# A change to a kernel

A Trainium2 kernel in raw Bass for eight cores. Each change is traced through the code before it is run; then its result is given, and at the end why.

## The inputs

From the reference program:

~~~python
kernel_name = 'mk_xattn_ffn_d4_seqx_r8_05b3f1'
~~~

The reference program's inputs, by name, type and shape, before any split over the cores:

~~~text
x: float32 [4, 256, 256]
ctx_2048: float32 [4, 256, 256]
itok_BxS_0_1023: int32 [4, 256]
itok_BxS_13_99985: int32 [4, 256]
mask_BxS2_bk0: bool [4, 256]
L0_ffn_w1: float32 [704, 256]
L0_ffn_w2: float32 [256, 704]
L0_ffn_w3: float32 [704, 256]
L1_ffn_router_w: float32 [8, 256]
L1_ffn_w1: float32 [8, 352, 256]
L1_ffn_w2: float32 [8, 256, 176]
L2_xattn_W_kvc: float32 [256, 64]
L2_xattn_W_dq: float32 [256, 96]
L2_xattn_W_uq: float32 [96, 2048]
L2_xattn_W_qr: float32 [96, 1024]
L2_xattn_W_uk: float32 [64, 2048]
L2_xattn_W_kr: float32 [64, 64]
L2_xattn_W_uv: float32 [64, 2048]
L2_xattn_W_o: float32 [2048, 256]
L2_ffn_gate_weight: float32 [32, 256]
L2_ffn_gate_up_proj: float32 [32, 192, 256]
L2_ffn_down_proj: float32 [32, 256, 96]
L3_ffn_Wq: float32 [256, 256]
L3_ffn_Wk: float32 [256, 256]
L3_ffn_Wv: float32 [256, 256]
L3_ffn_Wo: float32 [256, 256]
L3_ffn_w_ln1: float32 [256]
L3_ffn_w_ln2: float32 [256]
L3_ffn_Wr: float32 [8, 256]
L3_ffn_Wg: float32 [8, 512, 256]
L3_ffn_Wu: float32 [8, 512, 256]
L3_ffn_Wd: float32 [8, 256, 512]
~~~

## The kernel

This version passes the check below. Parts that the changes do not touch are left out, as marked.

~~~python
from contextlib import ExitStack
import numpy as np
import concourse.bass as bass
from concourse import mybir
F32 = mybir.dt.float32
BF16 = mybir.dt.bfloat16
F32R = mybir.dt.float32r
I32 = mybir.dt.int32
U8 = mybir.dt.uint8
ALU = mybir.AluOpType
ACT = mybir.ActivationFunctionType
AX = mybir.AxisListType
NCORES = 8
P = 128
B, S, D = 4, 256, 256
T = S
NT = T // P
KD = D // P
# ... lines 19 to 29 left out
SCALE2 = 1.0 / float(np.sqrt(HD2 + R2))
H3, HD3 = 16, 16
HP3 = 32
SCALE3 = 1.0 / float(np.sqrt(HD3))
VOCAB, E_TOK = 12500, 4
PAIRS = H2 // 2
QUADS = NT * H2 // 4
# ... lines 37 to 78 left out
FIRST_FILLS = (("own", 0, 4), ("rope", 0, 7), ("own", 1, 5), ("own", 2, 2), ("own", 3, 3), ("rope", 1, 6))
# ... lines 80 to 94 left out
        self.eng, self.sem, self.n = eng, sem, 0
# ... lines 96 to 100 left out
def build(nc, a, out):
    ctx = ExitStack()
    with ctx:
        def sb(name, shape, dt=F32):
            return ctx.enter_context(nc.sbuf_tensor(name, shape, dt))
        sems = {}
        def sem(name):
            if name not in sems:
                sems[name] = ctx.enter_context(nc.semaphore(name))
            return sems[name]
        def arena(name, size, whole_dt=F32):
            whole = sb(name, [P, size // 4], whole_dt)
            end = [0]
            def piece(shape, dt=whole_dt, at=None):
                n = int(np.prod(shape[1:])) * mybir.dt.size(dt) // 4
# ... lines 116 to 124 left out
        ps = ctx.enter_context(nc.psum_tensor("ps", [P, 8, 512], F32))
# ... lines 126 to 144 left out
        ctxTf = ctxT[:, :, :].rearrange("p k s -> p (k s)")
        ctx_sb = sb("ctx_sb", [P, KD, D])
        big = arena("big", 64 * 1024)
        w1T, w3T = (big([P, KD * F0]) for _ in range(2))
        w2T = big([FC0, NC0 * D])
        w1q, w3q = (big([P, KD, F0], BF16) for _ in range(2))
        w2q = big([FC0, NC0, D], BF16)
        WuqT, WukT, WuvT = big([P, H2, QC]), big([P, H2, KVC]), big([P, H2, KVC])
        Wo2 = big([P, H2, D])
        Wqr = big([QC, H2, R2])
        qs = [[big([P, 2, S], at=0 if j == 0 and p == 0 else None) for p in range(2)] for j in range(4)]
        E = [big([P, 4, S]) for _ in range(4)]
        ET = [big([P, 8, P]) for _ in range(2)]
        oT = [big([P, 8, P]) for _ in range(NT)]
        Wq3, Wk3 = (big([P, KD, H3 * HP3]) for _ in range(2))
        Wv3 = big([P, KD, D])
        Wo3 = big([P, QUADS3, D])
        wln1, wln2 = big([P, D]), big([P, D])
        v3 = big([P, NT, H3, HP3], at=0)
        kept_sg, kept_u = big([P, KEPT, T], at=16 * 1024), big([P, KEPT, T])
        rounded = arena("rounded", 41 * 1024, F32R)
        h_hi, h_lo = ([rounded([P, 2 * T]) for _ in range(2)] for _ in range(2))
        down_hi, down_lo = ([rounded([P, D]) for _ in range(DOWN_SLOTS)] for _ in range(2))
        gate_hi, gate_lo = ([rounded([P, 2 * D]) for _ in range(GATE_SLOTS)] for _ in range(2))
        absolute = rounded([P, NC0 * D], at=0)
        q_hi, q_lo = rounded([P, 4, 2, S], at=0), rounded([P, 4, 2, S])
        small = arena("small", 16 * 1024)
        xq, xqT = small([P, NT, D], BF16), small([P, KD, T], BF16)
        ctxq = small([P, KD, S], BF16)
        ctxqf = ctxq.rearrange("p k s -> p (k s)")
        sg0, h0_first = small([P, 2, F0H]), small([P, 2, F0H])
        hq = [small([P, F0], BF16) for _ in range(NT)]
        hqT = [small([FC0, NC0, P], BF16) for _ in range(NT)]
        E1, ET1 = small([P, NT, S], at=0), small([P, NT, S])
        sg4, h4 = ([small([P, T], at=0 if j == 0 and n == 0 else None) for j in range(2)] for n in range(2))
# ... lines 180 to 186 stand in the diff
        early = len(units)
        units += [raw[:, 2 * j:2 * j + 2, :].rearrange("p r n -> p (r n)") for j in range(RAW // 2)]
        before_attn3 = len(units)
        units += [big([P, UNIT], at=16 * 1024 if j == 0 else None) for j in range(4)]
        gu4_hi = [rounded([P, KD, 512], at=0 if j == 0 else None) for j in range(SPLIT4)]
        gu4_lo = [rounded([P, KD, 512]) for _ in range(SPLIT4)]
        owner = sb("owner", [P, 32], BF16)
        owners1 = sb("owners1", [P, MOES["moe1"]["E"], REST1], BF16)
        cw_parts = sb("cw_parts", [P, NT, P], BF16)
        cwT, cwT3 = sb("cwT", [P, T], BF16), sb("cwT3", [P, T], BF16)
        amc, amx = (sb(n, [P, NT * KD]) for n in ("amc", "amx"))
        ds, qs8 = (sb(n, [P, 2, NT * KD]) for n in ("ds", "qs8"))
        dsx, dsw, qsx, qsw = ds[:, 0, :], ds[:, 1, :], qs8[:, 0, :], qs8[:, 1, :]
        amc_top, amc_diag = sb("amc_top", [4, 1]), sb("amc_diag", [4, 4])
        sxw = sb("sxw", [P, NT, KD, 2])
        wsum, wmean, wscale = (sb(n, [P, 3]) for n in ("wsum", "wmean", "wscale"))
        amr, deq, qsc, gsc, usc = (sb(n, [P, NT]) for n in ("amr", "deq", "qsc", "gsc", "usc"))
        amh, qsh, dqh = (sb(n, [P, NT]) for n in ("amh", "qsh", "dqh"))
        mask_words = sb("mask_words", [P, S // 4], I32)
        mask_all = mask_words[:, :].bitcast(U8)
        maskneg = sb("maskneg", [1, S], BF16)
        valid = sb("valid", [P, 1])
        mx1, es1, rs1 = (sb(n, [P, NT]) for n in ("mx1", "es1", "rs1"))
        logit, left = (sb(n, [P, NT, 48]) for n in ("logit", "left"))
        top, pick = (sb(n, [P, NT, 8]) for n in ("top", "pick"))
        rt = sb("rt", [P, NT])
        prob_ps, rest_ps = (ps[:, 7, at:at + 64].rearrange("p (t e) -> p t e", t=NT) for at in (64, 128))
        renorm_ps, sums_ps, out_ps = (ps[:, 7, at:at + NT * 8].rearrange("p (t e) -> p t e", t=NT) for at in (192, 224, 256))
        going_on = sb("going_on", [P, NT * 8])
        inv_ps = ps[:, 7, 288:288 + NT]
        prob, cw = sb("prob", [P, NT, 32]), sb("cw", [P, NT, 32])
        router1, router2, router4 = sb("router1", [P, KD, 8]), sb("router2", [P, KD, 32]), sb("router4", [P, KD, E4])
        tok, seg = sb("tok", [P, NT], I32), sb("seg", [P, NT], I32)
        tge = sb("tge", [P, E_TOK, NT])
        segf, segl = sb("segf", [P, NT]), sb("segl", [P, NT])
        Wkvc, Wdq, Wkr = sb("Wkvc", [P, KD, KVC]), sb("Wdq", [P, KD, QC]), sb("Wkr", [KVC, R2])
        absorbed = arena("absorbed", 12 * 1024)
        Aq, Aqr = absorbed([QC, H2, P]), absorbed([QC, H2, R2])
        owners2 = absorbed([P, 32, MOES["moe2"]["F"]], BF16, at=0)
        Ak, Akr = sb("Ak", [KVC, P]), sb("Akr", [KVC, P])
        Bo = sb("Bo", [P, H2 // 2, D])
        h0 = (h0_first, Bo[:, H2 // 4:, :].rearrange("p j d -> p (j d)")[:, 0:F0].rearrange("p (a b) -> p a b", a=2))
        ctx_scaled = Bo[:, 0:2, :].rearrange("p j d -> p (j d)")
        h0f = [h.rearrange("p a b -> p (a b)") for h in h0]
        kvT = sb("kvT", [KVC, S])
        kvc = sb("kvc", [P, KD, KVC])
        KT, KT_sin = sb("KT", [P, S]), tmp[:, 0:S]
        KT_hi, KT_lo = sb("KT_hi", [P, S], F32R), sb("KT_lo", [P, S], F32R)
        qcT = sb("qcT", [QC, S])
        qcos, qsin, kidx = (sb(n, [P, S]) for n in ("qcos", "qsin", "kidx"))
        kcos, ksin = xl[:, 0, :], xl[:, 1, :]
        out01 = sb("out01", [P, NT, S], BF16)
        out01t = tmp[:, S:2 * S]
        nmx, esum, ersum = (sb(n, [P, 2, 4]) for n in ("nmx", "esum", "ersum"))
        def quad_scores(i):
            b = 2 * (i % 2)
# ... lines 243 to 248 stand in the diff
        def gate_parts(name, w):
            g = w[:, 0:D].rearrange("p (k f) -> p k f", k=KD)
            return (g,) if MOES[name]["same"] else (g, w[:, D:2 * D].rearrange("p (k f) -> p k f", k=KD))
        def gate_width(n):
            return chunk_width(n) - D
        def weights_row(name):
            return cwT3 if name == "moe3" else cwT
        def owners(name, c):
            if name == "moe3":
                return owner[:, c // 2:c // 2 + 1].to_broadcast([P, P])
            if name == "moe1" and c < MOES["moe1"]["E"]:
                return owner[:, c:c + 1].to_broadcast([P, P])
            if name == "moe1":
                return owners1[:, :, :].rearrange("p e f -> p (e f)")[:, (c - MOES["moe1"]["E"]) * P:][:, 0:P]
            return owners2.rearrange("p e f -> p (e f)")[:, c * P:(c + 1) * P]
        def turned_cw(name):
            return bank16(CWT_BANK[name])[:, 2 * T:3 * T]
        def weighed(name, c):
            return ps[:, CB_BANKS[c // 2 % 3], c % 2 * T:(c % 2 + 1) * T]
        def residual(name, t):
            if name in ("attn1", "moe1"):
                return ps[:, 4 * (1 - t), 0:D]
            return ps[:, 7, t * D:(t + 1) * D]
        def cw_part(j, experts, n):
            return cw_parts[:, 0:n, 32 * j:32 * j + experts]
        def unit_parts(u):
            w = units[u % len(units)]
            return (w[:, 0:KD * 512].rearrange("p (k f) -> p k f", k=KD),
                    w[:, KD * 512:UNIT].rearrange("p (j d) -> p j d", j=2))
        block = ctx.enter_context(nc.Block())
        @block.sync
        def _(sp):
            def load(dst, name, sm):
                sp.dma_start(dst, a[name]).then_inc(sem(sm), 16)
            load(x[:, :, :], "x", "x_loaded")
            load(ctxT[:, :, :], "ctxT", "ctxT_loaded")
            load(ident16[:, :], "ident16", "consts_loaded")
            load(ident[:, :], "ident", "consts_loaded")
            load(w1T[:, :], "w1T", "w0_loaded0")
            load(w3T[:, :], "w3T", "w0_loaded1")
            load(w2T[:, :], "w2T", "w0_loaded2")
            sp.dma_start(mask_words[:, :], a["mask"].partition_broadcast(P).rearrange("p o t -> p (o t)")
                         ).then_inc(sem("mask_loaded"), 16)
            load(ctx_sb[:, :, :], "ctx", "ctx_loaded")
            load(tok[:, :], "tok", "tokens_loaded")
            load(seg[:, :], "seg", "tokens_loaded")
            load(WuqT, "WuqT", "query_loaded")
            load(WukT, "WukT", "query_loaded")
            for dst, n in ((WuvT, "WuvT"), (Wqr, "Wqr"), (Wkvc[:, :, :], "Wkvc"),
                           (Wdq[:, :, :], "Wdq"), (Wkr[:, :], "Wkr"), (qcos[:, :], "qcos"), (qsin[:, :], "qsin"),
                           (kcos, "kcos"), (ksin, "ksin"), (kidx[:, :], "kidx"), (Wo2, "Wo2")):
                load(dst, n, "attn2_loaded")
# ... lines 301 to 308 stand in the diff
                    sp.wait_ge(sem("down_split"), n - RAW + 1)
                sp.dma_start(raw[:, n % RAW, 0:chunk_width(n)], a[f"{name}_w"][c]).then_inc(sem(f"raw{n % RAW}_loaded"), 16)
            for n in range(LOADED_FIRST):
                load_chunk(n)
# ... lines 313 to 320 stand in the diff
                load_chunk(n)
            for u in range(UNITS):
                if u == 0:
                    sp.wait_ge(sem("attn2_y_ready"), QUADS)
                elif u == early:
                    sp.wait_ge(sem("down_split"), CHUNKS)
                elif u == before_attn3:
                    sp.wait_ge(sem("attn_o_done"), QUADS + QUADS3)
                elif u >= len(units):
                    sp.wait_ge(sem("down_done"), CHUNKS + u - len(units) + 1)
                sp.dma_start(units[u % len(units)], a["moe4_w"][u]).then_inc(sem(f"unit{u % len(units)}_loaded"), 16)
            sp.wait_ge(sem("out_ready"), 1)
            sp.dma_start(out, xn[:, 0, :]).then_inc(sem("stored"), 16)
            sp.wait_ge(sem("stored"), 16)
        @block.gpsimd
        def _(pool):
            G = nc.gpsimd
            def inverse_root(name, to=rstd, n=NT):
                pool.wait_ge(sem("var_ready"), NORM[name] + 1)
                G.tensor_tensor(to[:, 0:n], rtmp[:, 0:n], neghalf[:, 0:n], ALU.pow).then_inc(sem("rstd_ready"), 1)
            def low_gate(n):
                width = gate_width(n)
                pool.wait_ge(sem("gate_hi_made"), n + 1)
                G.tensor_tensor(gate_lo[n % GATE_SLOTS][:, 0:width], raw[:, n % RAW, 0:width],
                                gate_hi[n % GATE_SLOTS][:, 0:width].bitcast(F32), ALU.subtract).then_inc(sem("gate_split"), 1)
            def low_down(n):
                pool.wait_ge(sem("down_hi_made"), n + 1)
                G.tensor_tensor(down_lo[n % DOWN_SLOTS], raw[:, n % RAW, gate_width(n):chunk_width(n)],
                                down_hi[n % DOWN_SLOTS].bitcast(F32), ALU.subtract).then_inc(sem("down_split"), 1)
            def first_low(n):
                for k in range(n, n + GATE_SLOTS):
                    low_gate(k)
                low_down(n)
            def low_parts(name, stop):
                m = MOES[name]
                for n in range(m["first"], m["first"] + m["N"]):
# ... lines 357 to 381 left out
            for n, (_, j, _) in enumerate(ACT_FILLS):
                pool.wait_ge(sem("q_own_saved"), n + 1)
                q1 = qs[j][0][KVC:P, :, :]
                G.tensor_tensor(q1, q1, qcos[KVC:P, :].unsqueeze(1).to_broadcast([P - KVC, 2, S]), ALU.mult
# ... lines 386 to 414 left out
        def _(act):
# ... lines 416 to 451 left out
            def absolute_sum(j):
                rows, n = ws[j].shape
# ... lines 454 to 456 left out
                A.activation(absolute[0:rows, 0:n], ws[j], ACT.Abs, accum_out=wsum[0:rows, j:j + 1]).then_inc(sem("wsum_ready"), 1)
            def to_whole(j):
                rows = ws[j].shape[0]
                A.activation(ws[j], ws[j], ACT.Identity, bias=rounding[0:rows, 0:1], scale=wscale[0:rows, j:j + 1]
# ... lines 461 to 499 left out
            for t in range(NT):
                act.wait_ge(sem("Aq_ready"), t + 1)
                some = slice(t * H2 // 2, (t + 1) * H2 // 2)
# ... lines 503 to 552 left out
            def query_hi(g):
                for hp in (2 * g, 2 * g + 1):
                    act.wait_ge(sem("q2_ready"), hp + 1)
                    if hp >= 4:
                        act.wait_ge(sem("attn_s_ready"), NT * (hp - 4) // 2 + NT)
                    A.copy(q_hi[:, hp % 4, :, :], qs[hp % 4][0]).then_inc(sem("q2_hi_ready"), 1)
            def move_turned2(p):
# ... lines 560 to 562 left out
                half = slice(1, 2) if p >= SHARE_FROM else slice(0, 2)
                A.copy(ET[p % 2][:, 4 * half.start:8, :].rearrange("p j t -> p (j t)"),
# ... lines 565 to 574 left out
            for i in range(QUADS + 3):
                if SHARE_FROM <= i - 2 < QUADS:
                    move_turned2(i - 2)
                if i < QUADS:
                    act.wait_ge(sem("attn_max_ready"), i + 1)
                    for h in range(4):
                        score = head_scores(i, h)
# ... lines 582 to 585 left out
                    move_turned2(i - 2)
                p = i - 3
                if 0 <= p < QUADS:
                    g, tt = p // 2, p % 2
                    act.wait_ge(sem("attn_o_done"), p + 1)
                    A.copy(oT[tt][:, 2 * g:2 * g + 2, :].rearrange("p j t -> p (j t)"), ps[:, 6, tt * T:(tt + 1) * T]
                           ).then_inc(sem("attn2_oT_ready"), 1)
                if i in (0, 2, 4):
                    query_hi(i // 2 + 1)
                if QUADS <= i + 1 < QUADS + GATE_SLOTS:
                    if i + 1 == QUADS:
                        act.wait_ge(sem("attn_s_ready"), QUADS)
                    high_gate(MOES["moe2"]["first"] + i + 1 - QUADS)
            m2 = MOES["moe2"]
            high_down(m2["first"])
            act.wait_ge(sem("q_filled"), len(ALL_FILLS))
            A.copy(owners2, owner[:, :].unsqueeze(2).to_broadcast([P, 32, MOES["moe2"]["F"]])).then_inc(sem("owners2_made"), 1)
            save_x("moe2")
            move_xnT("moe2")
            split_xT("moe2")
            route_exp("moe2", 32)
            moe_silu("moe2")
            save_x("moe3")
            split_xT("moe3")
            moe_silu("moe3")
            def high_part4(u):
                act.wait_ge(sem(f"unit{u % len(units)}_loaded"), 16 * (u // len(units) + 1))
                if u >= SPLIT4:
                    act.wait_ge(sem("gu_ready"), CHUNKS + u - SPLIT4 + 1)
                A.copy(gu4_hi[u % SPLIT4], unit_parts(u)[0]).then_inc(sem("gu4_hi_made"), 1)
            act.wait_ge(sem("down_done"), CHUNKS)
            high_part4(0)
            high_part4(1)
            save_x("ln3", 1)
            A.copy(xl[:, 0, :], ps[:, 0, 0:D]).then_inc(sem("xl_saved"), 1)
            move_xnT("attn3")
# ... lines 622 to 628 stand in the diff
                if p >= 2:
                    act.wait_ge(sem("attn3_y_ready"), p - 1)
                A.copy(o3T[p % 2], ps[:, 6, 0:P]).then_inc(sem("attn3_oT_ready"), 1)
            move_keys(0)
            high_part4(2)
            move_keys(1)
            high_part4(3)
            def exp3(i):
                act.wait_ge(sem("attn_max_ready"), QUADS + i + 1)
                for h in range(4):
                    hh = 4 * i + h
                    score = head_scores(i, h)
                    ins = A.activation(score, score, ACT.Exp, bias=nmx[:, i % 2, h:h + 1], scale=-1.0,
                                       accum_out=es3[:, hh:hh + 1])
                ins.then_inc(sem("attn_e_ready"), 1)
            def move_turned3(p):
                act.wait_ge(sem("attn_e_turned"), QUADS + p + 1)
                if p >= 2:
                    act.wait_ge(sem("attn_o_done"), QUADS + p - 1)
                A.copy(ET[p % 2][:, 4:8, :].rearrange("p j t -> p (j t)"), ps[:, 5, :]).then_inc(sem("attn_et_act"), 1)
            exp3(0)
            exp3(1)
            move_keys(2)
            move_keys(3)
            for p in range(QUADS3):
                if p >= 2:
                    move_o3(p - 2)
                if p + 1 == QUADS3 - 1:
                    exp3(p + 1)
                move_turned3(p)
                if 2 <= p + 1 < QUADS3 - 1:
                    exp3(p + 1)
            move_o3(QUADS3 - 2)
            move_o3(QUADS3 - 1)
            act.wait_ge(sem("xn_ready"), XN_ALL["moe4"])
            A.copy(xl[:, 0, :], ps[:, 7, 0:D]).then_inc(sem("xl_saved"), 1)
# ... lines 665 to 682 left out
        def _(pe):
# ... lines 684 to 690 left out
            def idle_products(name):
                bank, n = IDLE[name]
                for _ in range(n):
# ... lines 694 to 933 left out
            for i in range(QUADS + 4):
                if i < QUADS:
# ... lines 936 to 940 left out
                    for h in range(4):
                        o = head_scores(i, h)
# ... lines 943 to 947 left out
                    ins.then_inc(sem("attn_s_ready"), 1)
# ... lines 949 to 951 left out
                if 0 <= p < QUADS:
# ... lines 953 to 959 left out
                    for h in range(4):
                        for c in range(KD):
                            j = (h % 2) * KD + c
                            ins = pe.transpose(ps[:, 4 + h // 2, j * P:(j + 1) * P], E[p % 4][:, h, c * P:(c + 1) * P],
                                               ident[:, :])
                    ins.then_inc(sem("attn_e_turned"), 1)
                p = i - 3
                if 0 <= p < QUADS:
                    tt = p % 2
                    pe.wait_ge(sem("attn_et_act"), p + 1)
                    if p >= SHARE_FROM:
                        pe.wait_ge(sem("attn2_et_dve"), p - SHARE_FROM + 1)
                    if p >= 1:
                        pe.wait_ge(sem("attn2_oT_ready"), p)
                    turned = ET[tt].rearrange("p (h c) t -> p h c t", c=KD)
                    for e in range(2):
                        o = ps[e * KVC:(e + 1) * KVC, 6, tt * T:(tt + 1) * T].rearrange("p (j t) -> p j t", t=P)
                        for c in range(KD):
                            ins = pe.matmul(o, kvc[:, c, :], turned[:, e::2, c, :], start=(c == 0), stop=(c == KD - 1))
                    ins.then_inc(sem("attn_o_done"), 1)
                if i == Y_FROM:
                    pe.wait_ge(sem("q_fill_read"), len(DVE_FILLS))
                    residual_first(x, NT)
                for p in range(i - 3) if i == Y_FROM else range(i - 4, i - 3):
                    if i >= Y_FROM and p < QUADS:
                        tt = p % 2
                        pe.wait_ge(sem("attn2_oT_ready"), p + 1)
                        for k in (p // 2 * 2, p // 2 * 2 + 1):
                            ins = pe.matmul(ps[:, 7, tt * D:(tt + 1) * D], oT[tt][:, k, :], Bo[:, k, :], start=False,
                                            stop=False, skip_group_check=True)
                        ins.then_inc(sem("attn2_y_ready"), 1)
            idle_products("moe2")
            turn_xn("moe2")
            router("moe2", router2, 32)
            moe_matmuls("moe2")
# ... lines 995 to 1001 stand in the diff
            pe.wait_ge(sem("x_saved"), SAVED["ln3"] + 1)
            def queries_keys(i):
                if i >= 2:
                    pe.wait_ge(sem("attn3_k_moved"), i - 1)
                rows = slice(i * P, (i + 1) * P)
                bank = 6 + i % 2
                for o, w, tokens in ((ps[:, bank, 0:P], Wq3, P), (ps[:, bank, P:P + S], Wk3, S)):
                    for k in range(KD):
                        ins = pe.matmul(o, w[:, k, rows], xnT[:, k, 0:tokens], start=(k == 0), stop=(k == KD - 1))
                ins.then_inc(sem("attn3_qk_ready"), 1)
            queries_keys(0)
            queries_keys(1)
            pe.wait_ge(sem("xl_saved"), 1)
# ... lines 1015 to 1026 stand in the diff
                        ins = pe.matmul(ps[:, 4, t * D:(t + 1) * D], xnT[:, k, t * P:(t + 1) * P], Wv3[:, k, :],
                                        start=(k == 0), stop=(k == KD - 1))
                ins.then_inc(sem("attn3_v_ready"), 1)
            def turn_probs3(p):
                pe.wait_ge(sem("attn3_p_ready"), p + 1)
                if p == 0:
                    pe.wait_ge(sem("attn3_v_moved"), 1)
                else:
                    pe.wait_ge(sem("attn_et_act"), QUADS + p)
                    pe.wait_ge(sem("attn3_et_dve"), p)
                for h in range(4):
                    for c in range(KD):
                        j = (h % 2) * KD + c
                        ins = pe.transpose(ps[:, 4 + h // 2, j * P:(j + 1) * P], E[p % 4][:, h, c * P:(c + 1) * P], ident[:, :])
                ins.then_inc(sem("attn_e_turned"), 1)
            def outputs3(p):
                pe.wait_ge(sem("attn_et_act"), QUADS + p + 1)
                pe.wait_ge(sem("attn3_et_dve"), p + 1)
                if p == 0:
                    pe.wait_ge(sem("attn3_k_moved"), QUADS3)
                    residual_first(xl, 1)
                else:
# ... lines 1049 to 1055 stand in the diff
                pe.wait_ge(sem("attn3_oT_ready"), p + 1)
                pe.matmul(ps[:, 7, 0:D], o3T[p % 2], Wo3[:, p, :], start=False, stop=False, skip_group_check=True
                          ).then_inc(sem("attn3_y_ready"), 1)
            scores3(0)
            scores3(1)
            values3()
            queries_keys(2)
            queries_keys(3)
            for i in range(2, QUADS3 + 2):
                turn_probs3(i - 2)
                if i < QUADS3:
                    scores3(i)
                    outputs3(i - 2)
                if 3 <= i <= QUADS3:
                    project3(i - 3)
            for p in range(QUADS3 - 2, QUADS3):
                outputs3(p)
                project3(p)
            idle_products("moe4")
            turn_xn("moe4", 1)
            router("moe4", router4, E4, 1)
            def gate_up4(u):
                if u >= SLOT_BANKS4:
                    pe.wait_ge(sem("h4_made"), u - SLOT_BANKS4 + 1)
                pe.wait_ge(sem("gu4_split"), u + 1)
                passes = [(v, w, k) for v, w in ((x_hi, gu4_hi), (x_lo, gu4_hi), (x_hi, gu4_lo)) for k in range(KD)]
                for i, (v, w, k) in enumerate(passes):
                    ins = pe.matmul(ps[:, u % SLOT_BANKS4, :], v[:, k, 0:P], w[u % SPLIT4][:, k, :], start=(i == 0),
                                    stop=(i == len(passes) - 1))
                ins.then_inc(sem("gu_ready"), 1)
            def turn_h4(u):
                pe.wait_ge(sem("h4_made"), u + 1)
                if u >= 2:
                    pe.wait_ge(sem("moe4_hT_ready"), u - 1)
                for j in range(2):
                    ins = pe.transpose(ps[:, 3 + u % 2, j * P:(j + 1) * P], h4[u % 2][:, j * P:(j + 1) * P], ident[:, :])
                ins.then_inc(sem("moe4_h_turned"), 1)
            def down4(u):
                _, d = unit_parts(u)
# ... lines 1095 to 1113 left out
        def _(dve):
            ch = Chain(dve, sem("dve_steps"))
            V = nc.vector
            def norm_stats(name, src, square=False, tiles=range(NT)):
# ... lines 1118 to 1123 left out
                some = slice(tiles.start, tiles.stop)
# ... lines 1125 to 1150 left out
            def split_xT(name, tiles=NT):
                some = slice(0, tiles * P)
# ... lines 1153 to 1160 left out
            def round_fp8(dst, v, scratch):
# ... lines 1162 to 1167 left out
                return V.tensor_tensor(dst, v, scratch, ALU.subtract)
            def groups(v):
                return v.rearrange("p (g n) -> p g n", n=P)
            def spread(v):
                return v.unsqueeze(2).to_broadcast([P, NT * KD, P])
# ... lines 1173 to 1203 left out
            ch.do(V.tensor_tensor(sxw[:, :, :, :], dsx.rearrange("p (t k) -> p t k", k=KD).unsqueeze(3).to_broadcast([P, NT, KD, 2]),
                                  dsw.rearrange("p (k n) -> p k n", k=KD).unsqueeze(1).to_broadcast([P, NT, KD, 2]), ALU.mult))
# ... lines 1206 to 1246 left out
            V.tensor_copy(owners1[:, :, :], owner[:, 0:MOES["moe1"]["E"]].unsqueeze(2).to_broadcast([P, MOES["moe1"]["E"], REST1])
# ... lines 1248 to 1259 left out
            for t in range(NT):
                b = 4 * (1 - t)
                one = slice(t, t + 1)
# ... lines 1263 to 1333 left out
            def normed_cw(name, E_, miss, n):
# ... lines 1335 to 1341 left out
                spread_rt = inv_ps[:, 0:n].unsqueeze(2).to_broadcast([P, n, E_])
# ... lines 1343 to 1358 left out
            def route_top2(name, n=NT):
# ... lines 1360 to 1370 left out
                V.tensor_tensor(prob[:, 0:n, 0:E_], lg, top[:, 0:n, 0:1].to_broadcast([P, n, E_]), ALU.subtract
# ... lines 1372 to 1376 left out
            def route_threshold(name):
# ... lines 1378 to 1385 left out
                V.tensor_tensor(prob[:, :, :], lg, rt[:, :].unsqueeze(2).to_broadcast([P, NT, E_]), ALU.subtract
# ... lines 1387 to 1393 left out
                spread_rt = inv_ps.unsqueeze(2).to_broadcast([P, NT, E_])
# ... lines 1395 to 1404 left out
                ch.do(V.tensor_tensor(renorm_ps, top[:, :, :], inv_ps.unsqueeze(2).to_broadcast([P, NT, 8]), ALU.mult))
# ... lines 1406 to 1415 left out
            def moe_hidden(name):
                m = MOES[name]
                for i in range(pairs(name)):
                    n, some = PAIRED[name] + i, min(2, m["N"] - 2 * i)
                    prod = ps[:, CB_BANKS[i % 3], 0:some * T]
                    kept = slice(2 * i % KEPT, 2 * i % KEPT + some)
# ... lines 1422 to 1454 left out
            def masked(i, left_out, scale):
                for h in range(4):
                    score = head_scores(i, h)
# ... lines 1458 to 1463 left out
            def read_rope(j, bank, hps):
                for hp in hps:
                    if hp >= 4:
                        dve.wait_ge(sem("q2_ready"), hp - 3)
                    for h in range(2):
                        rows = slice(h * R2, (h + 1) * R2)
                        ins = V.tensor_tensor(qs[hp % 4][1][KVC:P, h, :], ps[rows, bank, hp % 2 * S:(hp % 2 + 1) * S],
                                              qsin[rows, :], ALU.mult)
# ... lines 1472 to 1475 left out
            def read_fill2(f):
                kind, j, bank = f
                dve.wait_ge(sem("q_filled"), ALL_FILLS.index(f) + 1)
                if kind == "own":
                    if j >= 4:
                        dve.wait_ge(sem("q2_split"), j - 3)
                    ins = V.tensor_tensor(qs[j % 4][0], ps[:, bank, :].rearrange("p (h s) -> p h s", s=S),
                                          qcos[:, :].unsqueeze(1).to_broadcast([P, 2, S]), ALU.mult)
# ... lines 1484 to 1493 left out
            own0, rope0, own1, _, _, rope1 = FIRST_FILLS
# ... lines 1495 to 1508 left out
            for i in range(QUADS + 2):
                if i < QUADS:
                    dve.wait_ge(sem("attn_s_ready"), i + 1)
                    masked(i, out01[:, i % 2, :], SCALE2)
                p = i - 1
                if 0 <= p < QUADS:
                    dve.wait_ge(sem("attn_e_ready"), p + 1)
                    ch.do(V.reciprocal(ersum[:, p % 2, :], esum[:, p % 2, :]))
                    ch.sync()
                    if p >= 4:
                        dve.wait_ge(sem("attn_e_turned"), p - 3)
                    V.tensor_tensor(E[p % 4], quad_scores(p), ersum[:, p % 2, :].unsqueeze(2).to_broadcast([P, 4, S]), ALU.mult
                                    ).then_inc(sem("attn2_p_ready"), 1)
                for f in FILLS.get(i, ()):
                    read_fill2(f)
                p = i - 2
                if SHARE_FROM <= p < QUADS:
                    dve.wait_ge(sem("attn_e_turned"), p + 1)
                    dve.wait_ge(sem("attn_o_done"), p - 1)
                    V.tensor_copy(ET[p % 2][:, 0:4, :].rearrange("p j t -> p (j t)"), ps[:, 4, :]).then_inc(sem("attn2_et_dve"), 1)
            dve.wait_ge(sem("attn2_y_ready"), QUADS)
            layernorm("moe2")
            move_xnT("moe2")
            split_xT("moe2")
            route_threshold("moe2")
            moe_hidden("moe2")
            layernorm("moe3")
            split_xT("moe3")
            moe_hidden("moe3")
            def after_moe3(t):
                return residual("ln3", t)
            norm_stats("ln3", after_moe3)
            dve.wait_ge(sem("rstd_ready"), NORM["ln3"] + 1)
            ch.do(V.tensor_tensor(rtmp[:, :], rstd[:, :], rstd[:, :], ALU.mult))
            ch.sync()
            ch.do(V.tensor_tensor(rtmp[:, :], rtmp[:, :], mv[:, :, 1], ALU.mult))
            ch.sync()
            V.tensor_scalar(rtmp[:, :], rtmp[:, :], LN_EPS, None, ALU.add).then_inc(sem("var_ready"), 1)
# ... lines 1547 to 1562 stand in the diff
            ch.sync()
            move_queries(0)
            def row_max3(i):
                dve.wait_ge(sem("attn_s_ready"), QUADS + i + 1)
                masked(i, causal01[:, :], SCALE3)
            def probs3(p):
                heads = slice(4 * p, 4 * p + 4)
                dve.wait_ge(sem("attn_e_ready"), QUADS + p + 1)
                ch.do(V.reciprocal(rs3[:, heads], es3[:, heads]))
                ch.sync()
                V.tensor_tensor(E[p % 4], quad_scores(p), rs3[:, heads].unsqueeze(2).to_broadcast([P, 4, S]), ALU.mult
                                ).then_inc(sem("attn3_p_ready"), 1)
            def move_turned3(p):
                dve.wait_ge(sem("attn_e_turned"), QUADS + p + 1)
                if p >= 2:
                    dve.wait_ge(sem("attn_o_done"), QUADS + p - 1)
                V.tensor_copy(ET[p % 2][:, 0:4, :].rearrange("p j t -> p (j t)"), ps[:, 4, :]).then_inc(sem("attn3_et_dve"), 1)
            move_queries(1)
            row_max3(0)
            row_max3(1)
            dve.wait_ge(sem("attn3_v_ready"), 1)
            V.tensor_copy(v3[:, :, :, 0:HD3], ps[:, 4, :].rearrange("p (t h d) -> p t h d", t=NT, d=HD3)
                          ).then_inc(sem("attn3_v_moved"), 1)
            for p in range(QUADS3):
                if p + 1 == QUADS3 - 1:
                    row_max3(p + 1)
                probs3(p)
                if p == 0:
                    move_queries(2)
                    move_queries(3)
                elif p + 1 < QUADS3 - 1:
                    row_max3(p + 1)
                if p < QUADS3 - 2:
                    move_turned3(p)
            move_turned3(QUADS3 - 2)
            move_turned3(QUADS3 - 1)
            dve.wait_ge(sem("attn3_y_ready"), QUADS3)
# ... lines 1600 to 1623 left out
def _shared(i):
    c = np.ascontiguousarray
    def inner(w):
        w = np.swapaxes(w, -1, -2)
        s = w.shape
        return c(np.swapaxes(w.reshape(*s[:-2], s[-2] // P, P, s[-1]), -3, -2))
    def chunks(g, u, d):
        side = [inner(w.reshape(-1, P, D)).reshape(-1, P, D) for w in (g, u) if w is not None]
        return c(np.concatenate(side + [np.swapaxes(d, 1, 2).reshape(-1, P, D)], 2))
    def unit_chunks(g, u, d):
        side = [inner(w.reshape(UNITS, 2 * P, D)) for w in (g, u)]
        gu = np.concatenate(side, 3).reshape(UNITS, P, -1)
        down = np.swapaxes(d, 1, 2).reshape(UNITS, 2, P, D).transpose(0, 2, 1, 3).reshape(UNITS, P, -1)
        return c(np.concatenate([gu, down], 2))
    def heads(w, h):
        return c(w.reshape(w.shape[0], h, -1).transpose(2, 1, 0))
    def padded(w):
        some = np.zeros((*w.shape[:-1], H3, HP3), w.dtype)
        some[..., :HD3] = w.reshape(*w.shape[:-1], H3, HD3)
        return c(some.reshape(*w.shape[:-1], -1))
    def rows1(w):
        return w.reshape(-1, D)[ORDER1]
    ctx, w1 = i["ctx_2048"], i["L1_ffn_w1"]
    return {
        "w1T": inner(i["L0_ffn_w1"]).reshape(P, -1), "w3T": inner(i["L0_ffn_w3"]).reshape(P, -1),
        "w2T": c(i["L0_ffn_w2"].T.reshape(NC0, FC0, D).transpose(1, 0, 2)).reshape(FC0, -1),
        "router1": inner(i["L1_ffn_router_w"]), "router2": inner(i["L2_ffn_gate_weight"]), "router4": inner(i["L3_ffn_Wr"]),
        "moe1_w": chunks(rows1(w1[:, :w1.shape[1] // 2]), rows1(w1[:, w1.shape[1] // 2:]),
                         np.swapaxes(rows1(np.swapaxes(i["L1_ffn_w2"], 1, 2)).reshape(1, -1, D), 1, 2)),
        "moe2_w": chunks(i["L2_ffn_gate_up_proj"][:, :96], i["L2_ffn_gate_up_proj"][:, 96:], i["L2_ffn_down_proj"]),
        "moe3_w": chunks(ctx, None, ctx), "moe4_w": unit_chunks(i["L3_ffn_Wg"], i["L3_ffn_Wu"], i["L3_ffn_Wd"]),
        "Wkvc": inner(i["L2_xattn_W_kvc"].T), "Wdq": inner(i["L2_xattn_W_dq"].T),
        "WuqT": heads(i["L2_xattn_W_uq"], H2), "WukT": heads(i["L2_xattn_W_uk"], H2), "WuvT": heads(i["L2_xattn_W_uv"], H2),
        "Wqr": i["L2_xattn_W_qr"].reshape(QC, H2, R2), "Wkr": i["L2_xattn_W_kr"],
        "Wo2": c(i["L2_xattn_W_o"].reshape(H2, HD2, D).transpose(1, 0, 2)),
        "Wq3": padded(inner(i["L3_ffn_Wq"])), "Wk3": padded(inner(i["L3_ffn_Wk"])), "Wv3": inner(i["L3_ffn_Wv"]),
        "Wo3": c(padded(i["L3_ffn_Wo"]).T.reshape(QUADS3, P, D).transpose(1, 0, 2)),
        "wln1": i["L3_ffn_w_ln1"].reshape(1, D), "wln2": i["L3_ffn_w_ln2"].reshape(1, D),
        "own_rows": np.repeat(np.eye(4, dtype=np.float32), HP3, 0),
        "ident": np.eye(P, dtype=np.float32), "ident16": np.eye(P).astype(mybir.dt.np(BF16)),
        "kidx": np.tile(np.arange(S, dtype=np.float32), (P, 1)),
    }
def _rotation(positions):
    half = R2 // 2
    inv_freq = 1.0 / 10000.0 ** (np.arange(half, dtype=np.float32) / half)
    ang = (positions.astype(np.float32)[None, :] * inv_freq[:, None]).astype(np.float32)
    cos, sin = np.ones((P, S), np.float32), np.empty((P, S), np.float32)
    cos[KVC:], sin[:] = np.tile(np.cos(ang), (2, 1)), np.tile(np.sin(ang), (4, 1))
    return cos, sin
def _own(i, core):
    c = np.ascontiguousarray
    b, half = core // HALVES, core % HALVES
    order = [half, 1 - half]
    positions = np.arange(S).reshape(HALVES, P)[order].reshape(-1)
    def tiles(v):
        return c(np.swapaxes(v.reshape(HALVES, P, *v.shape[1:])[order], 0, 1))
    qcos, qsin = _rotation(positions)
    kcos, ksin = _rotation(np.arange(S))
    ctx = i["ctx_2048"][b]
    return {
        "x": tiles(i["x"][b]), "tok": tiles(i["itok_BxS_13_99985"][b]), "seg": tiles(i["itok_BxS_0_1023"][b]),
        "ctx": c(ctx.reshape(KD, P, D).transpose(1, 0, 2)),
        "ctxT": c(ctx.T.reshape(KD, P, S).transpose(1, 0, 2)),
        "mask": c(i["mask_BxS2_bk0"][b]).reshape(1, S).view(np.int32),
        "qcos": qcos, "qsin": qsin, "kcos": kcos, "ksin": ksin,
        "causal01": (positions[None, :] > positions[:P, None]).astype(mybir.dt.np(BF16)),
    }
def kernel(**inputs):
    import concourse.bacc as bacc
    from concourse.bass_utils import run_bass_kernel_spmd
    i = {k: np.asarray(v) for k, v in inputs.items()}
    shared = _shared(i)
    maps = [{f"in_{k}": np.ascontiguousarray(v) for k, v in {**shared, **_own(i, core)}.items()} for core in range(NCORES)]
    nc = bacc.Bacc("TRN2", target_bir_lowering=False, num_devices=NCORES)
    aps = {k[3:]: nc.dram_tensor(k, v.shape, mybir.dt.from_np(v.dtype), kind="ExternalInput").ap() for k, v in maps[0].items()}
    out = nc.dram_tensor("out", (P, D), F32, kind="ExternalOutput").ap()
    build(nc, aps, out)
    got = run_bass_kernel_spmd(nc, maps, core_ids=list(range(NCORES)))
    return np.stack([got.results[core]["out"] for core in range(NCORES)]).reshape(B, S, D)
~~~

## The check

Each version is built for the chip and then run in the instruction-level simulator with its race detector on. The run must end, and the outputs must be finite and agree with the reference within bounds. A version can fail by a data race, a semaphore race, a deadlock, NaN or inf, wrong values, a read of memory that it has not written, or a refusal by the build. The simulator fills memory that was never written with NaN and refuses most reads of bytes that still belong to an earlier tile.

## Change 1, to the kernel above

~~~diff
--- before.py
+++ after.py
@@ -180,7 +180,7 @@
         hT4 = [small([P, 2, P], at=10 * 1024 if j == 0 else None) for j in range(2)]
         o3T = [small([P, P]) for _ in range(2)]
         k3 = [small([P, S], at=0 if j == 0 else None) for j in range(2)]
-        q3 = [small([P, 4, P]) for _ in range(2)]
+        q3 = [small([P, P]) for _ in range(2)]
         raw = sb("raw", [P, RAW, 3 * D])
         UNIT = KD * 512 + 2 * D
         units = [big([P, UNIT], at=4 * 1024), big([P, UNIT]), big([P, UNIT], at=40 * 1024)]
@@ -243,6 +243,10 @@
             return ps[:, b:b + 2, :].rearrange("p a (h s) -> p (a h) s", h=2)
         def head_scores(i, h):
             return ps[:, 2 * (i % 2) + h // 2, (h % 2) * S:(h % 2 + 1) * S]
+        def row_tile3(i, h):
+            return 2 * (i % 2) + h // 2
+        def head3(i, h):
+            return 4 * (2 * (i // 2) + h % 2) + row_tile3(i, h)
         own_rows = sb("own_rows", [P, 4])
         causal01 = sb("causal01", [P, S], BF16)
         es3, rs3 = sb("es3", [P, H3]), sb("rs3", [P, H3])
@@ -301,8 +305,8 @@
             load(router1[:, :, :], "router1", "routers_loaded")
             load(router2[:, :, :], "router2", "routers_loaded")
             load(router4[:, :, :], "router4", "routers_loaded")
+            load(own_rows[:, :], "own_rows", "causal_loaded")
             load(causal01[:, :], "causal01", "causal_loaded")
-            load(own_rows[:, :], "own_rows", "causal_loaded")
             def load_chunk(n):
                 name, c = chunk_moe(n)
                 if n >= RAW:
@@ -313,8 +317,13 @@
             sp.wait_ge(sem("Aq_ready"), 2)
             sp.wait_ge(sem("Bo_ready"), 4)
             sp.wait_ge(sem("Aqr_ready"), 1)
-            for dst, n in ((Wq3, "Wq3"), (Wk3, "Wk3"), (Wv3, "Wv3"), (Wo3, "Wo3")):
+            for dst, n in ((Wq3, "Wq3"), (Wk3, "Wk3"), (Wv3, "Wv3")):
                 load(dst, n, "attn3_loaded")
+            for odd in range(2):
+                for h in range(4):
+                    r = row_tile3(odd, h) * HP3
+                    sp.dma_start(Wo3[h * HP3:(h + 1) * HP3, odd::2, :], a["Wo3"][r:r + HP3, h % 2::2, :]
+                                 ).then_inc(sem("attn3_loaded"), 16)
             for dst, n in ((wln1, "wln1"), (wln2, "wln2")):
                 sp.dma_start(dst, a[n].partition_broadcast(P).rearrange("p o t -> p (o t)")).then_inc(sem("attn3_loaded"), 16)
             for n in range(LOADED_FIRST, CHUNKS):
@@ -622,7 +631,7 @@
             def move_keys(i):
                 act.wait_ge(sem("attn3_q_moved"), i + 1)
                 if i >= 2:
-                    act.wait_ge(sem("attn_s_ready"), QUADS + i - 1)
+                    act.wait_ge(sem("attn_s_ready"), QUADS + 2)
                 A.copy(k3[i % 2], ps[:, 6 + i % 2, P:P + S]).then_inc(sem("attn3_k_moved"), 1)
             def move_o3(p):
                 act.wait_ge(sem("attn_o_done"), QUADS + p + 1)
@@ -995,7 +1004,7 @@
             idle_products("moe3")
             turn_xn("moe3")
             moe_matmuls("moe3")
-            pe.wait_ge(sem("attn3_loaded"), 16 * 6)
+            pe.wait_ge(sem("attn3_loaded"), 16 * 13)
             idle_products("attn3")
             turn_xn("attn3")
             wait_xnT("attn3")
@@ -1015,12 +1024,11 @@
             def scores3(i):
                 if i >= 2:
                     pe.wait_ge(sem("attn3_p_ready"), i - 1)
-                pe.wait_ge(sem("attn3_k_moved"), i + 1)
-                for h in range(4):
-                    o = head_scores(i, h)
-                    ins = pe.matmul(o, q3[i % 2][:, h, :], k3[i % 2], start=True, stop=True)
+                pe.wait_ge(sem("attn3_k_moved"), 2 * (i // 2) + 2)
+                for h in (0, 2, 1, 3):
+                    rows = slice(row_tile3(i, h) * HP3, (row_tile3(i, h) + 1) * HP3)
+                    ins = pe.matmul(head_scores(i, h), q3[h % 2][rows, :], k3[h % 2][rows, :], start=True, stop=True)
                 ins.then_inc(sem("attn_s_ready"), 1)
-            pe.wait_ge(sem("causal_loaded"), 32)
             def values3():
                 for t in range(NT):
                     for k in range(KD):
@@ -1049,7 +1057,7 @@
                     pe.wait_ge(sem("attn3_oT_ready"), p)
                 for h in range(4):
                     for c in range(KD):
-                        ins = pe.matmul(ps[h * HP3:(h + 1) * HP3, 6, 0:P], v3[:, c, 4 * p + h, :], ET[p % 2][:, h * KD + c, :],
+                        ins = pe.matmul(ps[h * HP3:(h + 1) * HP3, 6, 0:P], v3[:, c, head3(p, h), :], ET[p % 2][:, h * KD + c, :],
                                         start=(c == 0), stop=(c == KD - 1))
                 ins.then_inc(sem("attn_o_done"), 1)
             def project3(p):
@@ -1547,16 +1555,15 @@
             for t in range(NT):
                 ch.do(V.tensor_scalar(ps[:, t, 0:D], after_moe3(t), mv[:, t, 0:1], rstd[:, t:t + 1], ALU.subtract, ALU.mult))
             ch.sync()
-            dve.wait_ge(sem("attn3_loaded"), 16 * 6)
+            dve.wait_ge(sem("attn3_loaded"), 16 * 13)
             normed("attn3", lambda t: V.scalar_tensor_tensor(xn[:, t, :], ps[:, t, 0:D], rstd2[:, t:t + 1], wln1,
                                                              ALU.mult, ALU.mult))
             move_xnT("attn3")
             def move_queries(i):
                 dve.wait_ge(sem("attn3_qk_ready"), i + 1)
                 if i >= 2:
-                    dve.wait_ge(sem("attn_s_ready"), QUADS + i - 1)
-                V.tensor_tensor(q3[i % 2], ps[:, 6 + i % 2, 0:P].unsqueeze(1).to_broadcast([P, 4, P]),
-                                own_rows[:, :].unsqueeze(2).to_broadcast([P, 4, P]), ALU.mult).then_inc(sem("attn3_q_moved"), 1)
+                    dve.wait_ge(sem("attn_s_ready"), QUADS + 2)
+                V.tensor_copy(q3[i % 2], ps[:, 6 + i % 2, 0:P]).then_inc(sem("attn3_q_moved"), 1)
             dve.wait_ge(sem("causal_loaded"), 32)
             ch.do(V.tensor_scalar(causal01[:, :], causal01[:, :], NEG, None, ALU.mult))
             ch.do(V.memset(v3, 0.0))
~~~

### Trace

1. The hunks, in order:
 - `q3` shrinks from two `[P, 4, P]` to two `[P, P]` pieces in `small`.
 - `row_tile3` and `head3` are added (index maps).
 - The `own_rows` and `causal01` loads swap; both increment `causal_loaded`.
 - The one `Wo3` load becomes eight DMAs of 32 partitions on `attn3_loaded`.
 - `move_keys` waits `attn_s_ready` at `QUADS + 2`.
 - PE waits `attn3_loaded` at 16*13.
 - `scores3` waits `attn3_k_moved` at `2 * (i // 2) + 2`, uses 32-row operands in head order 0, 2, 1, 3; the PE wait on `causal_loaded` goes.
 - `outputs3` indexes `v3` by `head3(p, h)`.
 - DVE waits 16*13; `move_queries` becomes a plain copy with the `QUADS + 2` wait.

2. Space. `k3` starts at 0 and takes two times 1024 bytes. `q3` took 2048 to 6144 and now takes 2048 to 3072. Could a later piece with no `at` have moved? After `q3` the printed code calls `sb` and `big`, and no further `small(`. The new bytes are a subset of the old ones, so no new alias with `h4` (2048 to 4096) or `o3T` arises.

3. Head mapping. `Wq3` is padded per head to 32 columns, so group g of `queries_keys(g)` puts head 4g+r on partitions 32r to 32r+31. With i=0, h=0..3 the row tiles are 0,0,1,1 and the buffers `h % 2` are 0,1,0,1: heads 0, 4, 1, 5. `head3(0, h)` = 4*(h%2) + h//2 = 0, 4, 1, 5. For i=1, row tiles 2,2,3,3: heads 2, 6, 3, 7; `head3` gives the same. For i=2 the buffers must hold groups 2 and 3: heads 8, 12, 9, 13; `head3(2, 1)` = 4*(2+1)+0 = 12. For i=3: 10, 14, 11, 15. All sixteen appear once. The maps agree.

4. `Wo3`. Input row block r of slice g holds head 4g+r. Destination block h of slice p must hold `head3(p, h)`, i.e. row tile `row_tile3(p, h)` of group `2*(p//2) + h%2`. The DMA for `odd`, `h` writes slices odd, odd+2 from source slices h%2, h%2+2, rows `row_tile3(odd, h) * HP3`. For p=3, h=2: odd=1, row tile 3, source slice 2: head 11. `head3(3, 2)` = 4*2+3 = 11. Both sides are [32, 2, 256]; dim 0 steps one partition and the stepped dim stays in the row. Eight blocks, four partition blocks times two parities, cover every byte once with disjoint writes.

5. `attn3_loaded` count: 3 + 8 + 2 = 13 DMAs, total 208. Both printed waits ask for 16*13, the full total, so no partial count can release them. The destination is guarded by the same `Aq_ready`, `Bo_ready`, `Aqr_ready` waits in front. Other users of this semaphore in left-out lines cannot be judged.

6. `causal_loaded`: two loads, total 32, and DVE waits 32 before touching `causal01`. Does the removed PE wait leave a read open? The attention-3 products on PE do not read `causal01` or `own_rows`. `own_rows` lost its DVE reader here, and the load now has no printed reader; a finished write nobody reads is harmless. DVE's 32 also means both loads landed, so the swap is indifferent.

7. Are `q3` and `k3` ready for `scores3`? `scores3(0)` reads both buffers of each and waits `attn3_k_moved` >= 2. ACT's `move_keys(1)` waits `attn3_q_moved` >= 2, so two key moves imply both query copies. `scores3(1)` waits 2 again. `scores3(2)` and `scores3(3)` wait 4, meaning groups 2 and 3 both moved. The read side closes.

8. Overwrite side. `move_keys(2)` overwrites `k3[0]`, now read by `scores3(0)` and `scores3(1)`. The wait `QUADS + 2` covers both; the same for `k3[1]` in `move_keys(3)` and for `q3` in `move_queries(2)` and `(3)`. Each `scores3` increments on its last issued matmul; the Trainium skill's TensorEngine page says matmuls complete in program order, so h=3 finishing means h=0, 2, 1 finished, even across row groups.

9. Can the stronger waits make a cycle? PE: `queries_keys(0)`, `(1)`, then scores 0 needs two key moves. ACT: `move_keys(0)`, `high_part4(2)`, `move_keys(1)`, `high_part4(3)`, `exp3(0)`; the two key moves need only `q_moved` 1 and 2. `high_part4(2)`'s wait is `unit2_loaded` and, for u=3, the SPLIT4-dependent wait on earlier `gu_ready` of moe3; neither needs attention-3 scores, as `before_attn3` is `early` plus the raw units and follows the first three units only. Unit 3 waits `down_split` at `CHUNKS`. DVE: `move_queries(0)`, `(1)` come before `row_max3(0)`, so copy 1 does not need a score. Scores 0 and 1 then reach `QUADS + 2`.
 Next PE does `values3`, `queries_keys(2)` (key moves >= 1) and `(3)` (>= 2), both already met. DVE runs the maxima, moves `v3`, `probs3(0)`, then `move_queries(2)` and `(3)`. ACT runs `exp3(0)`, `exp3(1)`, `move_keys(2)`, `(3)`, giving 4. PE: `turn_probs3(0)`, then `scores3(2)` needs p_ready 1 and key moves 4. DVE issues both query copies before `move_turned3(0)`, so 4 is reachable. `row_max3(2)` follows `probs3(1)` on DVE and needs only `scores3(2)`. At i=3, `scores3(3)` needs p_ready 2, given by `probs3(1)`. No cycle.

10. PSUM banks under row tiling. The Trainium skill's PSUM page forbids two row tiles writing one bank at once. Head h of quad i writes bank `2 * (i % 2) + h // 2`, and its row tile is the same number: row tile 0 to bank 0, 1 to 1, 2 to 2, 3 to 3. Order 0, 2, 1, 3 alternates banks, and the second product in a bank uses the same row tile. Could a full-height product share banks 0 to 3 in between? The neighbours `queries_keys` use banks 6, 7; `values3` 4; `turn_probs3` 4, 5; `outputs3` 6, and 7 in `residual_first`; `project3` 7. Closed. The two products per bank write disjoint columns with `start=True`, `stop=True`; clearing bits leaves data, so the first half survives.

11. Bank reuse against DVE and ACT: `scores3(2)` waits p_ready 1, after `probs3(0)` finished reading banks 0, 1; `scores3(3)` waits 2 for banks 2, 3. First use still follows `xl_saved`. Bank 6 or 7: ACT's key copy follows DVE's query copy by `attn3_q_moved`, and `queries_keys(2)` follows the key copy.

12. Operand legality. Stationary `q3[..][rows, :]` is [32, 128], moving `k3[..][rows, :]` is [32, 256], same start partition; output is [128, 256] fp32, half a bank. Start 96 occurs for row tile 3; the TensorEngine page lists 0/32/64/96 as row positions. `V.tensor_copy` has one PSUM input and an SBUF output, legal. Dropping the mask is right, since the row slice now picks the head; padding rows are zero in both operands anyway.

13. Softmax bookkeeping: `es3[:, 4*i+h]` and `rs3` are indexed by quad position on both sides, and the causal mask is the same for every head, so permuting heads is harmless. `ET[.., h * KD + c]` meets `v3` of `head3(p, h)`, whose result lands on block h and meets `Wo3` block h. Closed by steps 3 and 4.

14. Weighing: no fault found. The riskiest new access is the row-tiled `scores3` reading both `q3`/`k3` buffers; the wait `2 * (i // 2) + 2` orders its reads and `QUADS + 2` the overwrites. Small residual risk lies in how the builder takes row position 96 and in unseen users of `attn3_loaded`. The forecast is a pass.

Verdict before the run: it passes the check (chance of passing: 86 in 100).

### Result

The version passed the check. It also gave the right result on a Trainium2 chip.

## Why change 1 passed

A near version failed with a data race:

~~~text
PsumBankConflict: PSUM bank conflict (core 0): PE WRITE(ps) and the earlier PE WRITE(ps) both use PSUM bank 0, partitions 0-31, and nothing orders them: the earlier instruction is PE instruction #1271 and engine PE is only synchronized with PE instructions through #1266. PSUM collision: two Tensor Engine matmuls from different row tiles (stationary operands at SBUF partitions 0 and 32, tiling mode 32x128) write the same PSUM bank quadrant (partitions 0-127 and 0-127) without ordering. The PE array runs different row tiles of one tiling mode concurrently; on trn2 this is NRT error 1004 (PSUM_COLLISION) at 4 or more fp32 columns per matmul and silently wrong sums at 1-2 columns.
[cut]
~~~

From that version to this one (the hunks that bear on the fault; 8 others are left out):

~~~diff
--- before.py
+++ after.py
@@ -244,4 +244,9 @@
         def head_scores(i, h):
             return ps[:, 2 * (i % 2) + h // 2, (h % 2) * S:(h % 2 + 1) * S]
+        def row_tile3(i, h):
+            return 2 * (i % 2) + h // 2
+        def head3(i, h):
+            return 4 * (2 * (i // 2) + h % 2) + row_tile3(i, h)
+        own_rows = sb("own_rows", [P, 4])
         causal01 = sb("causal01", [P, S], BF16)
         es3, rs3 = sb("es3", [P, H3]), sb("rs3", [P, H3])
@@ -1014,9 +1025,8 @@
                 if i >= 2:
                     pe.wait_ge(sem("attn3_p_ready"), i - 1)
-                pe.wait_ge(sem("attn3_k_moved"), i + 1)
-                for h in range(4):
-                    o = head_scores(i, h)
-                    rows = slice(h * HP3, (h + 1) * HP3)
-                    ins = pe.matmul(o, q3[i % 2][rows, :], k3[i % 2][rows, :], start=True, stop=True)
+                pe.wait_ge(sem("attn3_k_moved"), 2 * (i // 2) + 2)
+                for h in (0, 2, 1, 3):
+                    rows = slice(row_tile3(i, h) * HP3, (row_tile3(i, h) + 1) * HP3)
+                    ins = pe.matmul(head_scores(i, h), q3[h % 2][rows, :], k3[h % 2][rows, :], start=True, stop=True)
                 ins.then_inc(sem("attn_s_ready"), 1)
             def values3():
~~~

The change could most easily have broken at the row-tiled products of `scores3`, where four 32-row matmuls per quad run with no wait between them. What keeps them right is that `row_tile3(i, h)` returns `2 * (i % 2) + h // 2`, which is also the bank index in `head_scores`. Each bank from 0 to 3 is therefore written by one row tile only: both products in bank 0 start at partition 0, and both in bank 1 at partition 32.

The near version kept the same `head_scores` but took `rows = slice(h * HP3, (h + 1) * HP3)`. Heads 0 and 1 of quad 0 then wrote bank 0 from partitions 0 and 32. The message names that bank, those two start partitions and "different row tiles", so the pair is likely h=0 and h=1 of `scores3(0)`. The deciding rule is in the PSUM page and in the message: two row tiles of one tiling mode must not write one bank quadrant unordered, and PE queue order does not separate them.

Regrouping the heads by bank makes each quad draw on two query groups. `2 * (i // 2) + 2`, `QUADS + 2`, `head3` and the eight `Wo3` copies carry that through.

The trace in hindsight. The forecast was right. Step 10 decided it: row tile equals bank for all four banks. Steps 3, 4, 7 and 8 close the head permutation and the two-group waits.

Step 9 is false in "the SPLIT4-dependent wait on earlier `gu_ready` of moe3": the line waits for `CHUNKS + u - SPLIT4 + 1`, above `CHUNKS`, so it would need a `gate_up4` product, which PE issues after attention 3. `SPLIT4` stands in left-out lines; no cycle follows only if u=3 is below it, and the passing run settles that. The value of `RAW` in that step was also unseen; `early` is 3, the length of the printed `units` list. The same sentence misplaces `before_attn3`: it comes after the three first units and the raw units, and the index right after the first three is `early`.

The run also settles the doubts left open in step 14: row position 96 and the other users of `attn3_loaded`.

To carry over. When a full-height matmul is replaced by 32-row tiles, list for each product its stationary start partition and its PSUM bank, and check that unordered products from different row tiles of one tiling mode never share a bank quadrant. If heads are permuted to achieve this, follow the permutation through the buffers' waits, the values and the output weights.
